# A change to a kernel

A Trainium2 kernel in raw Bass. Each change is traced through the code before it is run; then its result is given, and at the end why.

## The inputs

From the reference program:

~~~python
kernel_name = 'mk_decoder_postln_d1_seqx_r8_c645d6'
~~~

The reference program's inputs, by name, type and shape:

~~~text
x: float32 [32, 64, 256]
ctx_512: float32 [32, 64, 64]
L0_attn_w_q: float32 [256, 256]
L0_attn_w_k: float32 [256, 256]
L0_attn_w_v: float32 [256, 256]
L0_attn_w_o: float32 [256, 256]
L0_ffn_gate_w: float32 [8, 256]
L0_ffn_w1: float32 [8, 128, 256]
L0_ffn_w2: float32 [8, 256, 128]
L0_ffn_w3: float32 [8, 128, 256]
L0_ffn_ws1: float32 [128, 256]
L0_ffn_ws2: float32 [256, 128]
L0_ffn_ws3: float32 [128, 256]
~~~

## The kernel

This version passes the check below. Parts that the changes do not touch are left out, as marked.

~~~python
from contextlib import ExitStack
import concourse.bass as bass
import numpy as np
from concourse import mybir
F32 = mybir.dt.float32
F32R = mybir.dt.float32r
F16 = mybir.dt.float16
BF16 = mybir.dt.bfloat16
ALU = mybir.AluOpType
ACT = mybir.ActivationFunctionType
AX = mybir.AxisListType
RMAX = bass.bass_isa.ReduceOp.max
RADD = bass.bass_isa.ReduceOp.add
P = 128
SEQ = 64
HID = 256
KC = HID // P
NE = 8
NB = 5
SH = 16
SD = HID // SH
SP_ = SH // 2
XP = 16
XD = 8
EPS = 1e-5
QB = 127.0
MAGIC = 12582912.0
TINY = 1e-30
C_IDENT = 0
C_SELA = C_IDENT + P
C_SELB = C_SELA + SP_ * P
C_DUP = C_SELB + XP * P
C_COS = C_DUP + P
C_SIN = C_COS + SD
C_MASKA = C_SIN + SD
C_HALF = C_MASKA + 2
C_RANK = C_HALF + 2
C_END = C_RANK + NE
# ... lines 39 to 60 left out
    def __init__(self, base, shift=0):
        self.base, self.shift = base, shift
        self.later = not isinstance(base, int) or base > 0
def decoder_layer(nc, x, x_perm, ctx_in, wq, wk, wv, wo, gate, w1, w2, w3, ws1, ws2, ws3, const, out):
    ntiles = x.shape[0]
    with ExitStack() as stack:
        def sb(name, shape, dt=F32):
            return stack.enter_context(nc.sbuf_tensor(name, shape, dt))
        def bank(name):
            return stack.enter_context(nc.psum_tensor(name, [P, 512], F32))
        def sem(name):
            return stack.enter_context(nc.semaphore(name))
        rises = {}
        def sig(name, per=1):
            handle = sem(name)
            rises[name] = per
            return handle
        def at(t, handle, n):
            per = rises[handle.name]
            return t.base * per + (t.shift * per + n)
        cst = sb("cst", [P, C_END])
        ident = cst[:, C_IDENT:C_IDENT + P]
        ident16 = sb("ident16", [P, P], F16)
        identb = sb("identb", [P, P], BF16)
# ... lines 85 to 102 left out
        COLS = (2 * NE + 2) * P + NE
        w13 = sb("w13", [P, KC, COLS])
        w13h = sb("w13h", [P, KC, COLS], F32R)
        w13l = sb("w13l", [P, KC, COLS], F32R)
# ... lines 107 to 117 left out
        xq = sb("xq", [P, HID], BF16)
        xqT = sb("xqT", [P, KC, P], BF16)
# ... lines 120 to 126 left out
        ks = sb("ks", [P, SP_, 2, 2, SEQ], F16)
# ... lines 128 to 171 left out
        PA = [bank("PA0"), bank("PA1")]
        PB = [bank("PB0"), bank("PB1")]
        UP = [bank("UP0"), bank("UP1")]
        TR = bank("TR")
        ACC = bank("ACC")
        ld_att, ld_ffn, ld_cst = [sem(f"ld_att{k}") for k in range(4)], sem("ld_ffn"), sem("ld_cst")
        set_up = sem("set_up")
        cst16 = sem("cst16")
        wabs_ready, wsum_ready, wchain = sem("wabs_ready"), sem("wsum_ready"), sem("wchain")
        watt_ready, ffn_hi, ffn_lo = sem("watt_ready"), sem("ffn_hi"), sem("ffn_lo")
# ... lines 182 to 185 left out
        xqT_ps, xqT_ready = sig("xqT_ps"), sig("xqT_ready")
        rnd_ready, rnd2_ready = sig("rnd_ready"), sig("rnd2_ready")
        scales = sig("scales")
        qk_ps, rope_ready, rope_sum = sig("qk_ps", 2), sig("rope_ready", 2), sig("rope_sum")
        qk_hi, q_lo, k_lo = sig("qk_hi", 2), sig("q_lo"), sig("k_lo")
        v_ps, gvd_ready, v_ready = sig("v_ps"), sig("gvd_ready"), sig("v_ready")
        qs_ps, ks_ps, qs_ready = sig("qs_ps"), sig("ks_ps"), sig("qs_ready")
        ks_even, ks_odd = sig("ks_even"), sig("ks_odd")
        sA_ps, mA_done, mhA_ready, mpA_ready = sig("sA_ps", 2), sig("mA_done", 2), sig("mhA_ready"), sig("mpA_ready")
        mTA_ps, mTA_ready = sig("mTA_ps"), sig("mTA_ready")
        eA_ps, probsA_ready, oA_ps = sig("eA_ps", 2), sig("probsA_ready", 2), sig("oA_ps")
        rsA_ready, att_ready, quant2 = sig("rsA_ready"), sig("att_ready"), sig("quant2", 3)
        xq2_ready, xq2T_ps, xq2T_ready, wo_ps = sig("xq2_ready"), sig("xq2T_ps"), sig("xq2T_ready"), sig("wo_ps")
        resA_ready, bnA, varA_ready = sig("resA_ready"), sig("bnA"), sig("varA_ready")
# ... lines 200 to 203 left out
        vB_ready, x1_hi, x1_lo = sig("vB_ready"), sig("x1_hi"), sig("x1_lo")
# ... lines 205 to 209 left out
        bnB, varB_ready, epsB, powB, rstdB_ready, x2_ready = (sig("bnB"), sig("varB_ready"), sig("epsB"), sig("powB"), sig("rstdB_ready"),
                                                        sig("x2_ready"))
        xT_ps, xTh_ready, xTl_ready = sig("xT_ps"), sig("xTh_ready"), sig("xTl_ready")
# ... lines 213 to 215 left out
        hTh_ready, hTl_ready, down_ps = sig("hTh_ready", NB), sig("hTl_ready", NB), sig("down_ps", NB)
# ... lines 217 to 219 left out
        def settle(eng):
            if eng not in held:
                held[eng] = sem(f"held{len(held)}")
            eng.sem_inc(held[eng], 1)
        def chain(eng, t, handle):
            count = [0]
            def link(ins):
                count[0] += 1
                ins.then_inc(handle, 1)
                eng.wait_ge(handle, at(t, handle, count[0]))
            return link
        def twice(ap, n):
            return ap.rearrange("p (n o d) -> p n o d", n=n, o=1).broadcast_to([P, n, 2, 32])
        def each(ap, n, d):
            return ap.rearrange("p (n o) -> p n o", o=1).broadcast_to([P, n, d])
        def heads(ap, d):
            return ap.rearrange("p (h d) -> p h d", d=d)
        LEFT_HI, LEFT_LO = slice(0, 3, 2), slice(1, 4, 2)
        RIGHT_HI, RIGHT_LO = slice(0, 4, 3), slice(1, 3)
        def width(n):
            return P if n == 0 else 2 * P
        def run(eng, turn, after={}):
            def single(i):
                turn(*[Tile(i - k) if 0 <= i - k < ntiles else None for k in range(-1, 4)])
            for i in range(-1, 8):
                single(i)
                if i + 1 in after:
                    after[i + 1]()
            with eng.Fori(8, ntiles - 1) as i:
                turn(Tile(i, 1), Tile(i), Tile(i, -1), Tile(i, -2), Tile(i, -3))
            for i in range(ntiles - 1, ntiles + 3):
                single(i)
        def rows(dram, t):
            if isinstance(t.base, int):
                n = t.base + t.shift
                return dram[n:n + 1].rearrange("a p c -> (a p) c")
            return dram[bass.ds(t.base + t.shift, 1)].rearrange("a p c -> (a p) c")
        block = stack.enter_context(nc.Block())
        @block.sync
        def _(sp):
            sp.dma_start(cst[:], const).then_inc(ld_cst, 16)
            for n, w in enumerate((wq, wk, wv, wo)):
                sp.dma_start(watt[:, n], w).then_inc(ld_att[n], 16)
            def load_x(t):
                if t.later:
                    sp.wait_ge(rnd_ready, at(t, rnd_ready, 0))
                sp.dma_start(xin[:], rows(x, t)).then_inc(xin_ld, 16)
            def load_residual(t):
                if t.later:
                    sp.wait_ge(resA_ready, at(t, resA_ready, 0))
                sp.dma_start(xres[:], rows(x_perm, t)).then_inc(xres_ld, 16)
            def load_context(t):
                if t.later:
                    sp.wait_ge(c_ready, at(t, c_ready, 0))
                sp.dma_start(ctxt[:], rows(ctx_in, t)).then_inc(ctxt_ld, 16)
            def load_context_v(t):
                if t.later:
                    sp.wait_ge(vB_ready, at(t, vB_ready, 0))
                for half in range(2):
                    sp.dma_start(ctxd[half * SEQ:(half + 1) * SEQ],
                                 rows(ctx_in, t).rearrange("(b k) d -> k b d", b=2)).then_inc(ctxd_ld, 16)
            def store(t):
                sp.wait_ge(y_ready, at(t, y_ready, 1))
                sp.dma_start(rows(out, t), y[:]).then_inc(y_out, 16)
            load_x(Tile(0))
            load_residual(Tile(0))
            load_context(Tile(0))
            load_context_v(Tile(0))
            for kc in range(KC):
                view = w13[:, kc, 0:NE * 2 * P].rearrange("p (b m n) -> p b m n", b=NE // 2, m=2)
                for m, w in enumerate((w1, w3)):
                    sp.dma_start(view[:, :, m], w[kc].rearrange("p (b n) -> p b n", b=NE // 2)).then_inc(ld_ffn, 16)
                for m, w in enumerate((ws1, ws3)):
                    first = (2 * NE + m) * P
                    sp.dma_start(w13[:, kc, first:first + P], w[kc]).then_inc(ld_ffn, 16)
            sp.dma_start(w13[:, :, (2 * NE + 2) * P:], gate).then_inc(ld_ffn, 16)
            sp.dma_start(w2f[:, 0:NE], w2).then_inc(ld_ffn, 16)
            sp.dma_start(w2f[:, NE], ws2).then_inc(ld_ffn, 16)
            load_x(Tile(1))
            load_x(Tile(2))
            for n in (1, 2):
                load_context(Tile(n))
                load_residual(Tile(n))
                load_context_v(Tile(n))
                load_x(Tile(n + 2))
            with sp.Fori(3, ntiles - 2) as i:
                load_context(Tile(i))
                load_residual(Tile(i))
                store(Tile(i, -3))
                load_context_v(Tile(i))
                load_x(Tile(i, 2))
            for n in (ntiles - 2, ntiles - 1):
                load_context(Tile(n))
                load_residual(Tile(n))
                store(Tile(n - 3))
                load_context_v(Tile(n))
            for n in (3, 2, 1):
                store(Tile(ntiles - n))
            sp.wait_ge(y_out, 16 * ntiles)
        FFN_LOADS = 16 * (4 * KC + 3)
        @block.vector
        def _(dve):
            V = nc.vector
# ... lines 323 to 340 left out
            def wlink(ins):
                nonlocal links
                links += 1
                ins.then_inc(wchain, 1)
                dve.wait_ge(wchain, links)
# ... lines 346 to 348 left out
            def ternary(k):
                wlink(V.tensor_scalar(wround[:], watt[:, k].rearrange("p k n -> p (k n)"), winv[:, k:k + 1], MAGIC,
                                      ALU.mult, ALU.add))
                wlink(V.tensor_scalar(wround[:], wround[:], MAGIC, 1.0, ALU.subtract, ALU.min))
                wlink(V.tensor_scalar(dest[k], wround[:].rearrange("p (k n) -> p k n", k=KC), -1.0, None, ALU.max))
# ... lines 354 to 361 left out
            wlink(V.tensor_scalar(v_c[:], wscale[:, 2:3], 1.0 / QB, None, ALU.mult))
            V.tensor_scalar(o_c[:], wscale[:, 3:4], 1.0 / QB, None, ALU.mult).then_inc(watt_ready, 1)
            def ternary_v_o():
                ternary(2)
                ternary(3)
                dve.sem_inc(watt_ready, 1)
            def low_parts_w13(kc):
                dve.wait_ge(ffn_hi, kc + 1)
                V.tensor_tensor(w13l[:, kc], w13[:, kc], w13h[:, kc].bitcast(F32), ALU.subtract).then_inc(ffn_lo, 1)
            def sums(t, st, res, res_ready, bn):
                dve.wait_ge(res_ready, at(t, res_ready, 1))
                V.bn_stats(st[:, 0:6], res[:]).then_inc(bn, 1)
            def mean_variance(t, st, bn, var_ready):
                dve.wait_ge(bn, at(t, bn, 1))
                settle(dve)
                V.bn_aggr(st[:, 6:8], st[:, 0:6]).then_inc(var_ready, 1)
            def quantise(t):
                link = chain(dve, t, quant)
                dve.wait_ge(xin_ld, at(t, xin_ld, 16))
                link(V.tensor_reduce(ga[:, 0:1], xin[:], axis=AX.X, op=ALU.max, apply_absolute_value=True))
                if t.later:
                    dve.wait_ge(scales, at(t, scales, 0))
                V.tensor_scalar(ga[:, 1:2], ga[:, 0:1], EPS, None, ALU.add).then_inc(g_ready, 1)
                link(V.tensor_scalar(ga[:, 2:3], ga[:, 0:1], EPS, 1.0 / QB, ALU.add, ALU.mult))
                link(V.reciprocal(ga[:, 2:3], ga[:, 2:3]))
                if t.later:
                    dve.wait_ge(xq_ready, at(t, xq_ready, 0))
                V.tensor_scalar(rnd[:], xin[:], ga[:, 2:3], MAGIC, ALU.mult, ALU.add).then_inc(rnd_ready, 1)
# ... lines 390 to 396 left out
                                           in1=table.rearrange("p (o d) -> p o d", o=1).broadcast_to([P, 2 * SH, SD]),
                                           op0=ALU.mult, op1=ALU.mult).then_inc(rope_ready, 1)
            def mask_k(t):
                dve.wait_ge(ks_ps, at(t, ks_ps, 1))
                if t.later:
                    dve.wait_ge(eA_ps, at(t, eA_ps, 0))
                V.tensor_scalar(ks[:, :, :, 0].rearrange("p h b t -> p (h b) t"), heads(PA[1][:].bitcast(F16), SEQ),
                                cst[:, C_MASKA:C_MASKA + 1], None, ALU.mult).then_inc(ks_even, 1)
            def maxima_a(t):
                for k in range(2):
                    dve.wait_ge(sA_ps, at(t, sA_ps, k + 1))
                    V.tensor_reduce(mA[:, k * 8:k * 8 + 8], heads(PA[k][:], SEQ), axis=AX.X,
                                    op=ALU.max).then_inc(mA_done, 1)
            def high_maxima_a(t):
                dve.wait_ge(mA_done, at(t, mA_done, 2))
                if t.later:
                    dve.wait_ge(mTA_ps, at(t, mTA_ps, 0))
                V.tensor_copy(mpA[:, 0:SH], mA[:]).then_inc(mhA_ready, 1)
            def low_maxima_a(t):
                dve.wait_ge(mhA_ready, at(t, mhA_ready, 1))
                V.tensor_tensor(mpA[:, SH:2 * SH], mA[:], mpA[:, 0:SH], ALU.subtract).then_inc(mpA_ready, 1)
            def normalise_a(t):
                dve.wait_ge(oA_ps, at(t, oA_ps, 1))
# ... lines 420 to 447 left out
            def copy_context(t):
                dve.wait_ge(cs_ps, at(t, cs_ps, 1))
                if t.later:
                    dve.wait_ge(eB_ps, at(t, eB_ps, 0))
                V.tensor_copy(cs[:].rearrange("p c b h t -> p (c b h t)"), PB[1][:].bitcast(F16)).then_inc(cs_ready, 1)
            def maxima_b(t, ks_):
                for k in ks_:
                    dve.wait_ge(sB_ps, at(t, sB_ps, k + 1))
                    V.tensor_reduce(mB[:, k * 8:k * 8 + 8], heads(PB[k % 2][:], SEQ), axis=AX.X,
                                    op=ALU.max).then_inc(mB_done, 1)
            def high_maxima_b(t):
                dve.wait_ge(mB_done, at(t, mB_done, 4))
                if t.later:
                    dve.wait_ge(mTB_ps, at(t, mTB_ps, 0))
                V.tensor_copy(mpB[:, 0:2 * XP], mB[:]).then_inc(mhB_ready, 1)
            def low_maxima_b(t):
                dve.wait_ge(mhB_ready, at(t, mhB_ready, 1))
                V.tensor_tensor(mpB[:, 2 * XP:4 * XP], mB[:], mpB[:, 0:2 * XP], ALU.subtract).then_inc(mpB_ready, 1)
# ... lines 466 to 474 left out
            def x_low(t):
                dve.wait_ge(xTh_ready, at(t, xTh_ready, 1))
                V.tensor_tensor(xTl[:], TR[:, 0:HID].rearrange("p (k t) -> p k t", k=KC), xTh[:].bitcast(F32),
                                ALU.subtract).then_inc(xTl_ready, 1)
# ... lines 479 to 499 left out
            def gated(t, n):
                w, k = width(n), n % 2
                dve.wait_ge(th_ready, at(t, th_ready, n + 1))
                V.scalar_tensor_tensor(out=ug[:, k, 0:w], in0=th[:, k, 0:w], scalar=1.0, in1=UP[k][:, 0:w],
                                       op0=ALU.add, op1=ALU.mult).then_inc(u_ready, 1)
# ... lines 505 to 520 left out
            def h_low(t, n):
                w, k = width(n), n % 2
                dve.wait_ge(hTh_ready, at(t, hTh_ready, n + 1))
                V.tensor_tensor(hTl[:, k, 0:w], TR[:, 0:w], hTh[:, k, 0:w].bitcast(F32),
                                ALU.subtract).then_inc(hTl_ready, 1)
# ... lines 526 to 531 left out
            def turn(n, a, b, c, d):
# ... lines 533 to 592 left out
                    gated(c, 4)
                    times_up(c, 4)
                    h_low(c, 3)
                if n:
                    quantise(n)
            dve.wait_ge(ld_cst, 16)
            dve.wait_ge(cst16, 1)
            run(dve, turn, {0: ternary_v_o, 1: lambda: low_parts_w13(0), 2: lambda: low_parts_w13(1)})
        @block.scalar
        def _(act):
            S = nc.scalar
            act.wait_ge(ld_cst, 16)
            S.copy(ident16[:], ident)
            S.copy(identb[:], ident)
            S.copy(selA[:], cst[:, C_SELA:C_SELB])
            S.copy(selB[:], cst[:, C_SELB:C_DUP]).then_inc(cst16, 1)
            def high_parts():
                act.wait_ge(ld_ffn, FFN_LOADS)
                for kc in range(KC):
                    S.copy(w13h[:, kc], w13[:, kc]).then_inc(ffn_hi, 1)
                S.copy(w2h[:], w2f[:]).then_inc(ffn_hi, 1)
            def normalise(dst, res, st):
                return S.activation(dst, res, ACT.Identity, scale=st[:, 8:9], bias=st[:, 10:11])
            def round_x(t):
                act.wait_ge(rnd_ready, at(t, rnd_ready, 1))
                if t.later:
                    act.wait_ge(xqT_ps, at(t, xqT_ps, 0))
                S.activation(xq[:], rnd[:], ACT.Copy, bias=-MAGIC).then_inc(xq_ready, 1)
            def round_att(t):
                act.wait_ge(rnd2_ready, at(t, rnd2_ready, 1))
                if t.later:
                    act.wait_ge(xq2T_ps, at(t, xq2T_ps, 0))
                S.activation(xq2[:], rnd2[:], ACT.Copy, bias=-MAGIC).then_inc(xq2_ready, 1)
            def copy_xqT(t):
                act.wait_ge(xqT_ps, at(t, xqT_ps, 1))
                if t.later:
                    act.wait_ge(v_ps, at(t, v_ps, 0))
                S.copy(xqT[:], PA[0][:, 0:P].bitcast(BF16).rearrange("p (k t) -> p k t", k=KC)).then_inc(xqT_ready, 1)
            def qk_high(t):
                act.wait_ge(rope_sum, at(t, rope_sum, 1))
                if t.later:
                    act.wait_ge(ks_ps, at(t, ks_ps, 0))
                S.copy(qk_parts[:, 0:SP_, LEFT_HI], twice(rope[:, 0:HID], SP_)).then_inc(qk_hi, 1)
                S.copy(qk_parts[:, SP_:2 * SP_, RIGHT_HI], twice(rope[:, HID:2 * HID], SP_)).then_inc(qk_hi, 1)
            def v_heads(t):
                act.wait_ge(v_ps, at(t, v_ps, 1))
                S.copy(gvd[:], PA[1][:, 0:2]).then_inc(gvd_ready, 1)
                act.wait_ge(gvd_ready, at(t, gvd_ready, 1))
                if t.later:
# ... lines 642 to 647 left out
                last.then_inc(v_ready, 1)
            def copy_stacks_a(t):
                act.wait_ge(qs_ps, at(t, qs_ps, 1))
                if t.later:
                    act.wait_ge(eA_ps, at(t, eA_ps, 0))
                S.copy(qs[:], heads(PA[0][:].bitcast(F16), P)).then_inc(qs_ready, 1)
                act.wait_ge(ks_even, at(t, ks_even, 1))
                S.activation(ks[:, :, :, 1].rearrange("p h b t -> p (h b) t"), heads(PA[1][:].bitcast(F16), SEQ), ACT.Copy,
                             scale=cst[:, C_MASKA + 1:C_MASKA + 2]).then_inc(ks_odd, 1)
            def copy_maxima_a(t):
                act.wait_ge(mTA_ps, at(t, mTA_ps, 1))
                if t.later:
                    act.wait_ge(eA_ps, at(t, eA_ps, 0))
                S.copy(mTA[:], PA[0][:, 0:P // 2].bitcast(BF16)).then_inc(mTA_ready, 1)
            def exp_a(t):
                if t.later:
                    act.wait_ge(oA_ps, at(t, oA_ps, 0))
                for k in range(2):
                    act.wait_ge(eA_ps, at(t, eA_ps, k + 1))
                    S.activation(probsA[:, 4 * k:4 * k + 4].rearrange("p h t -> p (h t)"), PA[k][:], ACT.Exp,
                                 scale=ga[:, 5:6]).then_inc(probsA_ready, 1)
            def copy_xq2T(t):
                act.wait_ge(xq2T_ps, at(t, xq2T_ps, 1))
                if t.later:
                    act.wait_ge(wo_ps, at(t, wo_ps, 0))
                S.copy(xq2T[:], TR[:, 0:P].bitcast(BF16).rearrange("p (k t) -> p k t", k=KC)).then_inc(xq2T_ready, 1)
            def norm_a(t):
                act.wait_ge(rstdA_ready, at(t, rstdA_ready, 1))
# ... lines 676 to 681 left out
            def copy_stacks_b(t):
                act.wait_ge(xs_ps, at(t, xs_ps, 1))
                if t.later:
                    act.wait_ge(eB_ps, at(t, eB_ps, 0))
                S.copy(xs[:], heads(PB[0][:].bitcast(F16), P)).then_inc(xs_ready, 1)
            def copy_maxima_b(t):
                act.wait_ge(mTB_ps, at(t, mTB_ps, 1))
                if t.later:
                    act.wait_ge(eB_ps, at(t, eB_ps, 0))
                S.copy(mTB[:], PB[0][:, 0:P // 2].bitcast(BF16)).then_inc(mTB_ready, 1)
# ... lines 692 to 698 left out
            def x_high(t):
                act.wait_ge(xT_ps, at(t, xT_ps, 1))
                if t.later:
                    act.wait_ge(up_ps, at(t, up_ps, 0))
                S.copy(xTh[:], TR[:, 0:HID].rearrange("p (k t) -> p k t", k=KC)).then_inc(xTh_ready, 1)
# ... lines 704 to 709 left out
            def norm_c(t):
                act.wait_ge(rstdC_ready, at(t, rstdC_ready, 1))
                if t.later:
                    act.wait_ge(y_out, at(t, y_out, 0))
                normalise(y[:], resC[:], stC).then_inc(y_ready, 1)
            def gate_tanh(t):
                act.wait_ge(up_ps, at(t, up_ps, 1))
                if t.later:
                    act.wait_ge(s_ready, at(t, s_ready, 0))
                S.activation(tanh_g[:], UP[0][:, 2 * P:2 * P + NE], ACT.Tanh, scale=0.5).then_inc(gate_th, 1)
# ... lines 720 to 737 left out
            def turn(n, a, b, c, d):
                if a:
                    copy_xqT(a)
                if d:
                    h_high(d, 4)
                if a:
                    v_heads(a)
                    qk_high(a)
                if b:
                    copy_xq2T(b)
                if c:
                    norm_b(c)
                    x_high(c)
                if b:
                    norm_a(b)
                if a:
                    copy_stacks_a(a)
                if c:
                    gate_tanh(c)
                    tanh_up(c, 0)
                if b:
                    copy_stacks_b(b)
                if d:
                    norm_c(d)
                if c:
                    tanh_up(c, 1)
                    h_high(c, 0)
                    tanh_up(c, 2)
                if a:
                    copy_maxima_a(a)
                if c:
                    h_high(c, 1)
                if a:
                    exp_a(a)
                if c:
                    tanh_up(c, 3)
                if b:
                    copy_maxima_b(b)
                if c:
                    h_high(c, 2)
                if b:
                    exp_b(b, (0, 1))
                if c:
                    tanh_up(c, 4)
                    h_high(c, 3)
                if b:
                    exp_b(b, (2, 3))
                if a:
                    round_att(a)
                if n:
                    round_x(n)
            run(act, turn, {1: high_parts})
        @block.gpsimd
        def _(pool):
            G = nc.gpsimd
            pool.wait_ge(wabs_ready, 4)
            G.partition_all_reduce(wsum[:], wabs[:], P, RADD).then_inc(wsum_ready, 1)
            pool.wait_ge(wsum_ready, 1)
            pool.wait_ge(set_up, 2)
            def low_parts_w2(experts):
                pool.wait_ge(ffn_hi, KC + 1)
                G.tensor_tensor(w2l[:, experts], w2f[:, experts], w2h[:, experts].bitcast(F32), ALU.subtract).then_inc(w2_lo, 1)
            def rstd(t, var_ready, st, eps_added, powered, rstd_ready):
                pool.wait_ge(var_ready, at(t, var_ready, 1))
                settle(pool)
                G.tensor_scalar(st[:, 9:10], st[:, 6:7], -1.0, None, ALU.mult)
                G.tensor_scalar(st[:, 7:8], st[:, 7:8], EPS, None, ALU.add).then_inc(eps_added, 1)
                pool.wait_ge(eps_added, at(t, eps_added, 1))
                G.tensor_tensor(st[:, 8:9], st[:, 7:8], neghalf[:], ALU.pow).then_inc(powered, 1)
                pool.wait_ge(powered, at(t, powered, 1))
                G.tensor_tensor(st[:, 10:11], st[:, 9:10], st[:, 8:9], ALU.mult).then_inc(rstd_ready, 1)
            def largest_g(t):
                pool.wait_ge(g_ready, at(t, g_ready, 1))
                if t.later:
                    pool.wait_ge(scales, at(t, scales, 0))
                settle(pool)
                G.partition_all_reduce(gall[:], ga[:, 1:2], P, RMAX).then_inc(gall_ready, 1)
                pool.wait_ge(gall_ready, at(t, gall_ready, 1))
# ... lines 816 to 832 left out
            def q_low(t):
                pool.wait_ge(qk_hi, at(t, qk_hi, 1))
                G.tensor_tensor(qk_parts[:, 0:SP_, LEFT_LO], twice(rope[:, 0:HID], SP_), qk_parts[:, 0:SP_, LEFT_HI],
                                ALU.subtract).then_inc(q_lo, 1)
            def k_low(t):
                pool.wait_ge(qk_hi, at(t, qk_hi, 2))
                G.tensor_tensor(qk_parts[:, SP_:2 * SP_, RIGHT_LO], twice(rope[:, HID:2 * HID], SP_),
                                qk_parts[:, SP_:2 * SP_, RIGHT_HI], ALU.subtract).then_inc(k_lo, 1)
# ... lines 841 to 880 left out
            def x1_low(t):
                pool.wait_ge(x1_hi, at(t, x1_hi, 1))
                G.tensor_tensor(x_parts[:, :, LEFT_LO], twice(x1[:], 8), x_parts[:, :, LEFT_HI],
                                ALU.subtract).then_inc(x1_lo, 1)
# ... lines 885 to 889 left out
            def turn(n, a, b, c, d):
                if a:
                    token_scales(a)
                    add_rope(a)
                if c:
                    residual_b(c)
                if a:
                    q_low(a)
                    k_low(a)
                if b:
                    context_parts(b)
                if c:
                    rstd(c, varB_ready, stB, epsB, powB, rstdB_ready)
                if b:
                    rstd(b, varA_ready, stA, epsA, powA, rstdA_ready)
                    x1_low(b)
                    context_v(b)
                if d:
                    rstd(d, varC_ready, stC, epsC, powC, rstdC_ready)
                if a:
                    largest_c(a)
                if n:
                    largest_g(n)
            pool.wait_ge(watt_ready, 1)
            run(pool, turn, {1: lambda: low_parts_w2(slice(0, NE // 2)), 2: lambda: low_parts_w2(slice(NE // 2, NE + 1))})
        @block.tensor
        def _(pe):
            T = nc.tensor
            pe.wait_ge(cst16, 1)
            pe.wait_ge(set_up, 2)
            pe.wait_ge(watt_ready, 1)
            def transpose_xq(t):
                pe.wait_ge(xq_ready, at(t, xq_ready, 1))
                if t.later:
                    pe.wait_ge(att_ready, at(t, att_ready, 0))
                for k in range(KC):
                    last = T.transpose(PA[0][:, 0:P].bitcast(BF16)[:, k * P:(k + 1) * P], xq[:, k * P:(k + 1) * P], identb[:])
                last.then_inc(xqT_ps, 1)
            def project_qk(t):
                pe.wait_ge(xqT_ready, at(t, xqT_ready, 1))
                for n, w in enumerate((wqk, wqk_rot)):
                    for k in range(KC):
                        last = T.matmul(PA[n][:], xqT[:, k], w[:, k], start=(k == 0), stop=(k == KC - 1))
                    last.then_inc(qk_ps, 1)
            def project_v(t):
                pe.wait_ge(rope_ready, at(t, rope_ready, 2))
                for b in range(2):
                    for h in range(2):
                        for k in range(KC):
                            T.matmul(PA[0][h * SEQ:(h + 1) * SEQ, b * P:(b + 1) * P], xqT[:, k, b * SEQ:(b + 1) * SEQ],
                                     wv_t[:, k].rearrange("p (h two d) -> p h two d", two=2, d=SD)[:, :, h],
                                     start=(k == 0), stop=(k == KC - 1))
                pe.wait_ge(scales, at(t, scales, 1))
                T.matmul(PA[1][:, 0:2], dup, gv[:], start=True, stop=True).then_inc(v_ps, 1)
            def stack_a(t):
                pe.wait_ge(q_lo, at(t, q_lo, 1))
                pe.wait_ge(k_lo, at(t, k_lo, 1))
                pe.wait_ge(v_ready, at(t, v_ready, 1))
                for pair in range(SP_):
                    last = T.transpose(PA[1][:].bitcast(F16)[:, pair * P:(pair + 1) * P],
                                       qk_parts[:, SP_ + pair].rearrange("p a d -> p (a d)"), ident16[:])
                last.then_inc(ks_ps, 1)
                for pair in range(SP_):
                    last = T.transpose(PA[0][:].bitcast(F16)[:, pair * P:(pair + 1) * P],
                                       qk_parts[:, pair].rearrange("p a d -> p (a d)"), ident16[:])
                last.then_inc(qs_ps, 1)
            def scores_a(t):
                pe.wait_ge(qs_ready, at(t, qs_ready, 1))
                pe.wait_ge(ks_odd, at(t, ks_odd, 1))
                for pair in range(SP_):
                    for b in range(2):
                        first = pair % 4 * P
                        last = T.matmul(PA[pair // 4][b * SEQ:(b + 1) * SEQ, first:first + P],
                                        qs[:, pair, b * SEQ:(b + 1) * SEQ], ks[:, pair, b].rearrange("p h t -> p (h t)"),
                                        start=True, stop=True)
                    if pair % 4 == 3:
                        last.then_inc(sA_ps, 1)
            def transpose_maxima_a(t):
                pe.wait_ge(mpA_ready, at(t, mpA_ready, 1))
                T.transpose(PA[0][:, 0:P // 2].bitcast(BF16), mpA[:], identb[:]).then_inc(mTA_ps, 1)
            def exponents_a(t):
                pe.wait_ge(mTA_ready, at(t, mTA_ready, 1))
                for pair in range(SP_):
                    first = pair % 4 * P
                    T.matmul(PA[pair // 4][:, first:first + P], selA[:, pair * P:(pair + 1) * P], mTA[:],
                             start=True, stop=False)
                    for b in range(2):
                        last = T.matmul(PA[pair // 4][:, first + b * SEQ:first + (b + 1) * SEQ],
                                        ks[:, pair, b].rearrange("p h t -> p (h t)"), qs[:, pair, b * SEQ:(b + 1) * SEQ],
                                        start=False, stop=(b == 1))
                    if pair % 4 == 3:
                        last.then_inc(eA_ps, 1)
            def attend_a(t):
                pe.wait_ge(probsA_ready, at(t, probsA_ready, 2))
                for pair in range(SP_):
                    first = pair * 2 * (SD + 1)
                    for b in range(2):
                        last = T.matmul(PA[0][b * SEQ:(b + 1) * SEQ, first:first + 2 * (SD + 1)],
                                        probsA[:, pair, b * SEQ:(b + 1) * SEQ],
                                        vA[:, b, pair].rearrange("p h d -> p (h d)"), start=True, stop=True)
                last.then_inc(oA_ps, 1)
            def transpose_xq2(t, older):
                pe.wait_ge(xq2_ready, at(t, xq2_ready, 1))
                if older:
                    pe.wait_ge(hTl_ready, at(older, hTl_ready, NB))
                for k in range(KC):
                    last = T.transpose(TR[:, 0:P].bitcast(BF16)[:, k * P:(k + 1) * P], xq2[:, k * P:(k + 1) * P], identb[:])
                last.then_inc(xq2T_ps, 1)
            def project_out(t):
                pe.wait_ge(xq2T_ready, at(t, xq2T_ready, 1))
                for k in range(KC):
                    last = T.matmul(TR[:, 0:HID], xq2T[:, k], wo_t[:, k], start=(k == 0), stop=(k == KC - 1))
                last.then_inc(wo_ps, 1)
            def stack_context(t):
                pe.wait_ge(c_ready, at(t, c_ready, 1))
                if t.later:
                    pe.wait_ge(probsB_ready, at(t, probsB_ready, 0))
# ... lines 1007 to 1020 left out
            def scores_b(t, banks):
                if 0 in banks:
                    pe.wait_ge(xs_ready, at(t, xs_ready, 1))
                    pe.wait_ge(cs_ready, at(t, cs_ready, 1))
                for n in banks:
                    if n >= 2:
                        pe.wait_ge(mB_done, at(t, mB_done, n - 1))
                    for cg in (2 * n, 2 * n + 1):
                        first = cg % 2 * 4 * SEQ
                        for b in range(2):
                            last = T.matmul(PB[n % 2][b * SEQ:(b + 1) * SEQ, first:first + 4 * SEQ],
                                            xs[:, cg, b * SEQ:(b + 1) * SEQ], cs[:, cg // 4, b].rearrange("p h t -> p (h t)"),
                                            start=True, stop=True)
                    last.then_inc(sB_ps, 1)
            def transpose_maxima_b(t):
                pe.wait_ge(mpB_ready, at(t, mpB_ready, 1))
                T.transpose(PB[0][:, 0:P // 2].bitcast(BF16), mpB[:], identb[:]).then_inc(mTB_ps, 1)
            def exponents_b(t, banks):
                if 0 in banks:
                    pe.wait_ge(mTB_ready, at(t, mTB_ready, 1))
                for n in banks:
                    if n >= 2:
                        pe.wait_ge(probsB_ready, at(t, probsB_ready, n - 1))
                    for hp in range(4 * n, 4 * n + 4):
                        c, cg, half = hp // 8, hp // 2, hp % 2
                        first = hp % 4 * P
                        T.matmul(PB[n % 2][:, first:first + P], selB[:, hp * P:(hp + 1) * P], mTB[:], start=True, stop=False)
                        for b in range(2):
                            last = T.matmul(PB[n % 2][:, first + b * SEQ:first + (b + 1) * SEQ],
                                            cs[:, c, b, 2 * half:2 * half + 2].rearrange("p h t -> p (h t)"),
                                            xs[:, cg, b * SEQ:(b + 1) * SEQ], start=False, stop=(b == 1))
                    last.then_inc(eB_ps, 1)
            def attend_b(t):
                pe.wait_ge(probsB_ready, at(t, probsB_ready, 4))
                pe.wait_ge(vB_ready, at(t, vB_ready, 1))
                for hp in range(XP):
                    first = hp * 2 * (XD + 1)
                    for b in range(2):
                        last = T.matmul(PB[0][b * SEQ:(b + 1) * SEQ, first:first + 2 * (XD + 1)],
                                        probsB[:, hp, b * SEQ:(b + 1) * SEQ],
                                        vB[:, b, hp // 8 * 2 + hp % 2].rearrange("p h d -> p (h d)"),
                                        start=True, stop=True)
                last.then_inc(oB_ps, 1)
            parts = [(a, w, k) for a, w in ((xTh, 0), (xTl, 0), (xTh, 1)) for k in range(KC)]
            def transpose_x2(t, younger, older):
                pe.wait_ge(x2_ready, at(t, x2_ready, 1))
                if younger:
                    pe.wait_ge(resA_ready, at(younger, resA_ready, 1))
                elif older:
                    pe.wait_ge(hTl_ready, at(older, hTl_ready, NB))
                for k in range(KC):
                    last = T.transpose(TR[:, k * P:(k + 1) * P], x2[:, k * P:(k + 1) * P], ident)
                last.then_inc(xT_ps, 1)
            def up(t, m):
                first, w_ = (4 * (m - 1) * P, 4 * P) if m else (2 * NE * P, 2 * P + NE)
                if m == 0:
                    pe.wait_ge(ffn_lo, KC)
                    pe.wait_ge(xTl_ready, at(t, xTl_ready, 1))
                if t.later or m >= 2:
                    pe.wait_ge(h_ready, at(t, h_ready, max(m - 1, 0)))
                for n, (a, w, k) in enumerate(parts):
                    last = T.matmul(UP[m % 2][:, 0:w_], a[:, k], (w13h, w13l)[w][:, k, first:first + w_],
                                    start=(n == 0), stop=(n == 5))
                last.then_inc(up_ps, 1)
            def transpose_h(t, m):
                pe.wait_ge(h_ready, at(t, h_ready, m + 1))
                if m:
                    pe.wait_ge(hTl_ready, at(t, hTl_ready, m))
                for e in range(width(m) // P):
                    last = T.transpose(TR[:, e * P:(e + 1) * P], hh[:, m % 2, e * P:(e + 1) * P], ident)
                last.then_inc(hT_ps, 1)
            def down(t, m):
                pe.wait_ge(hTl_ready, at(t, hTl_ready, m + 1))
                if m == 0:
                    pe.wait_ge(w2_lo, 2)
                if m == 0 and t.later:
                    pe.wait_ge(resC_ready, at(t, resC_ready, 0))
                for e in range(width(m) // P):
                    ex = 2 * (m - 1) + e if m else NE
                    for n, (a, w) in enumerate(((hTh, w2h), (hTl, w2h), (hTh, w2l))):
                        last = T.matmul(ACC[:, 0:HID], a[:, m % 2, e * P:(e + 1) * P], w[:, ex],
                                        start=(m == 0 and n == 0), stop=(m == NB - 1 and e == 1 and n == 2))
                last.then_inc(down_ps, 1)
            def turn(n, a, b, c, d):
                if a:
                    transpose_xq(a)
                if d:
                    down(d, 3)
                if a:
                    project_qk(a)
                if d:
                    transpose_h(d, 4)
                if c:
                    attend_b(c)
                if d:
                    down(d, 4)
                if a:
                    project_v(a)
                if b:
                    transpose_xq2(b, d)
                    project_out(b)
                if c:
                    transpose_x2(c, b, d)
                if a:
                    stack_a(a)
                if c:
                    up(c, 0)
                    up(c, 1)
                if b:
                    stack_context(b)
                    stack_x1(b)
                if a:
                    scores_a(a)
                if c:
                    transpose_h(c, 0)
                if b:
                    scores_b(b, (0, 1))
                if c:
                    down(c, 0)
                    up(c, 2)
                if a:
                    transpose_maxima_a(a)
                if b:
                    scores_b(b, (2, 3))
                if c:
                    transpose_h(c, 1)
                if a:
                    exponents_a(a)
                if c:
                    down(c, 1)
                    up(c, 3)
                if b:
                    transpose_maxima_b(b)
                if c:
                    transpose_h(c, 2)
                if a:
                    attend_a(a)
                if b:
                    exponents_b(b, (0, 1))
                if c:
                    down(c, 2)
                    up(c, 4)
                    transpose_h(c, 3)
                if b:
                    exponents_b(b, (2, 3))
            def weights_v_o():
                pe.wait_ge(watt_ready, 2)
            run(pe, turn, {0: weights_v_o})
def kernel(x, ctx_512, L0_attn_w_q, L0_attn_w_k, L0_attn_w_v, L0_attn_w_o, L0_ffn_gate_w, L0_ffn_w1, L0_ffn_w2,
# ... lines 1170 to 1172 left out
    def chunks(w):
        w = np.asarray(w)
        return w.T.reshape(KC, P, w.shape[0]).transpose(1, 0, 2)
    def experts(w):
        w = np.asarray(w)
        return w.transpose(2, 0, 1).reshape(KC, P, -1)
# ... lines 1179 to 1195 left out
    args = [nc.dram_tensor(k, v.shape, mybir.dt.from_np(v.dtype), kind="ExternalInput").ap() for k, v in arrays.items()]
    shape = arrays["x"].shape
    out = nc.dram_tensor("out", shape, F32, kind="ExternalOutput").ap()
# ... lines 1199 to 1202 left out
~~~

## The check

Each version is built for the chip and then run in the instruction-level simulator with its race detector on. The run must end, and the outputs must be finite and agree with the reference within bounds. A version can fail by a data race, a semaphore race, a deadlock, NaN or inf, wrong values, a read of memory that it has not written, or a refusal by the build. The simulator fills memory that was never written with NaN and refuses most reads of bytes that still belong to an earlier tile. The race detector takes semaphore waits and drains, with what follows from them, as order. Queue order serves between TensorE's matmuls and transposes, except in the row-tile case below; on another engine it does not order a compute instruction's write after an earlier compute instruction's read, whatever the distance. It also counts as data races, when nothing orders them, two engines on one PSUM bank and 32-partition quadrant, reads included; two matmuls from different row tiles of one tiling mode into one bank and quadrant; and two Pool instructions in which different Q7 cores both read or both write the same 16 partitions, the cores being counted from each operand's start partition. A wait on an engine's compute instruction covers its earlier compute instructions. Most reads of SBUF or PSUM bytes last written under another tensor's name are refused, padding included.

## Change 1, to the kernel above

~~~diff
--- before.py
+++ after.py
@@ -190,7 +190,7 @@
         qk_hi, q_lo, k_lo = sig("qk_hi", 2), sig("q_lo"), sig("k_lo")
         v_ps, gvd_ready, v_ready = sig("v_ps"), sig("gvd_ready"), sig("v_ready")
         qs_ps, ks_ps, qs_ready = sig("qs_ps"), sig("ks_ps"), sig("qs_ready")
-        ks_even, ks_odd = sig("ks_even"), sig("ks_odd")
+        ks_ready = sig("ks_ready")
         sA_ps, mA_done, mhA_ready, mpA_ready = sig("sA_ps", 2), sig("mA_done", 2), sig("mhA_ready"), sig("mpA_ready")
         mTA_ps, mTA_ready = sig("mTA_ps"), sig("mTA_ready")
         eA_ps, probsA_ready, oA_ps = sig("eA_ps", 2), sig("probsA_ready", 2), sig("oA_ps")
@@ -257,9 +257,9 @@
         block = stack.enter_context(nc.Block())
         @block.sync
         def _(sp):
-            sp.dma_start(cst[:], const).then_inc(ld_cst, 16)
             for n, w in enumerate((wq, wk, wv, wo)):
                 sp.dma_start(watt[:, n], w).then_inc(ld_att[n], 16)
+            sp.dma_start(cst[:], const).then_inc(ld_cst, 16)
             def load_x(t):
                 if t.later:
                     sp.wait_ge(rnd_ready, at(t, rnd_ready, 0))
@@ -365,9 +365,10 @@
                 ternary(2)
                 ternary(3)
                 dve.sem_inc(watt_ready, 1)
-            def low_parts_w13(kc):
-                dve.wait_ge(ffn_hi, kc + 1)
-                V.tensor_tensor(w13l[:, kc], w13[:, kc], w13h[:, kc].bitcast(F32), ALU.subtract).then_inc(ffn_lo, 1)
+            def low_parts_w13():
+                for kc in range(KC):
+                    dve.wait_ge(ffn_hi, kc + 1)
+                    V.tensor_tensor(w13l[:, kc], w13[:, kc], w13h[:, kc].bitcast(F32), ALU.subtract).then_inc(ffn_lo, 1)
             def sums(t, st, res, res_ready, bn):
                 dve.wait_ge(res_ready, at(t, res_ready, 1))
                 V.bn_stats(st[:, 0:6], res[:]).then_inc(bn, 1)
@@ -400,8 +401,10 @@
                 dve.wait_ge(ks_ps, at(t, ks_ps, 1))
                 if t.later:
                     dve.wait_ge(eA_ps, at(t, eA_ps, 0))
-                V.tensor_scalar(ks[:, :, :, 0].rearrange("p h b t -> p (h b) t"), heads(PA[1][:].bitcast(F16), SEQ),
-                                cst[:, C_MASKA:C_MASKA + 1], None, ALU.mult).then_inc(ks_even, 1)
+                for h in range(2):
+                    last = V.tensor_scalar(ks[:, :, :, h].rearrange("p h b t -> p (h b) t"), heads(PA[1][:].bitcast(F16), SEQ),
+                                           cst[:, C_MASKA + h:C_MASKA + h + 1], None, ALU.mult)
+                last.then_inc(ks_ready, 1)
             def maxima_a(t):
                 for k in range(2):
                     dve.wait_ge(sA_ps, at(t, sA_ps, k + 1))
@@ -596,8 +599,7 @@
                 if n:
                     quantise(n)
             dve.wait_ge(ld_cst, 16)
-            dve.wait_ge(cst16, 1)
-            run(dve, turn, {0: ternary_v_o, 1: lambda: low_parts_w13(0), 2: lambda: low_parts_w13(1)})
+            run(dve, turn, {0: ternary_v_o, 1: low_parts_w13})
         @block.scalar
         def _(act):
             S = nc.scalar
@@ -606,10 +608,11 @@
             S.copy(identb[:], ident)
             S.copy(selA[:], cst[:, C_SELA:C_SELB])
             S.copy(selB[:], cst[:, C_SELB:C_DUP]).then_inc(cst16, 1)
-            def high_parts():
+            def high_parts_w13():
                 act.wait_ge(ld_ffn, FFN_LOADS)
                 for kc in range(KC):
                     S.copy(w13h[:, kc], w13[:, kc]).then_inc(ffn_hi, 1)
+            def high_parts_w2():
                 S.copy(w2h[:], w2f[:]).then_inc(ffn_hi, 1)
             def normalise(dst, res, st):
                 return S.activation(dst, res, ACT.Identity, scale=st[:, 8:9], bias=st[:, 10:11])
@@ -627,7 +630,7 @@
                 act.wait_ge(xqT_ps, at(t, xqT_ps, 1))
                 if t.later:
                     act.wait_ge(v_ps, at(t, v_ps, 0))
-                S.copy(xqT[:], PA[0][:, 0:P].bitcast(BF16).rearrange("p (k t) -> p k t", k=KC)).then_inc(xqT_ready, 1)
+                S.copy(xqT[:], TR[:, 0:P].bitcast(BF16).rearrange("p (k t) -> p k t", k=KC)).then_inc(xqT_ready, 1)
             def qk_high(t):
                 act.wait_ge(rope_sum, at(t, rope_sum, 1))
                 if t.later:
@@ -651,9 +654,6 @@
                 if t.later:
                     act.wait_ge(eA_ps, at(t, eA_ps, 0))
                 S.copy(qs[:], heads(PA[0][:].bitcast(F16), P)).then_inc(qs_ready, 1)
-                act.wait_ge(ks_even, at(t, ks_even, 1))
-                S.activation(ks[:, :, :, 1].rearrange("p h b t -> p (h b) t"), heads(PA[1][:].bitcast(F16), SEQ), ACT.Copy,
-                             scale=cst[:, C_MASKA + 1:C_MASKA + 2]).then_inc(ks_odd, 1)
             def copy_maxima_a(t):
                 act.wait_ge(mTA_ps, at(t, mTA_ps, 1))
                 if t.later:
@@ -786,7 +786,7 @@
                     round_att(a)
                 if n:
                     round_x(n)
-            run(act, turn, {1: high_parts})
+            run(act, turn, {1: high_parts_w13, 2: high_parts_w2})
         @block.gpsimd
         def _(pool):
             G = nc.gpsimd
@@ -911,22 +911,27 @@
                 if n:
                     largest_g(n)
             pool.wait_ge(watt_ready, 1)
-            run(pool, turn, {1: lambda: low_parts_w2(slice(0, NE // 2)), 2: lambda: low_parts_w2(slice(NE // 2, NE + 1))})
+            run(pool, turn, {2: lambda: low_parts_w2(slice(0, NE // 2)), 3: lambda: low_parts_w2(slice(NE // 2, NE + 1))})
         @block.tensor
         def _(pe):
             T = nc.tensor
             pe.wait_ge(cst16, 1)
             pe.wait_ge(set_up, 2)
             pe.wait_ge(watt_ready, 1)
-            def transpose_xq(t):
+            def reader(*readers):
+                return next((r for r in readers if r[1]), None)
+            def transpose_xq(t, last_reader):
                 pe.wait_ge(xq_ready, at(t, xq_ready, 1))
-                if t.later:
-                    pe.wait_ge(att_ready, at(t, att_ready, 0))
+                if last_reader:
+                    handle, tile, n = last_reader
+                    pe.wait_ge(handle, at(tile, handle, n))
                 for k in range(KC):
-                    last = T.transpose(PA[0][:, 0:P].bitcast(BF16)[:, k * P:(k + 1) * P], xq[:, k * P:(k + 1) * P], identb[:])
+                    last = T.transpose(TR[:, 0:P].bitcast(BF16)[:, k * P:(k + 1) * P], xq[:, k * P:(k + 1) * P], identb[:])
                 last.then_inc(xqT_ps, 1)
             def project_qk(t):
                 pe.wait_ge(xqT_ready, at(t, xqT_ready, 1))
+                if t.later:
+                    pe.wait_ge(att_ready, at(t, att_ready, 0))
                 for n, w in enumerate((wqk, wqk_rot)):
                     for k in range(KC):
                         last = T.matmul(PA[n][:], xqT[:, k], w[:, k], start=(k == 0), stop=(k == KC - 1))
@@ -955,7 +960,7 @@
                 last.then_inc(qs_ps, 1)
             def scores_a(t):
                 pe.wait_ge(qs_ready, at(t, qs_ready, 1))
-                pe.wait_ge(ks_odd, at(t, ks_odd, 1))
+                pe.wait_ge(ks_ready, at(t, ks_ready, 1))
                 for pair in range(SP_):
                     for b in range(2):
                         first = pair % 4 * P
@@ -988,15 +993,19 @@
                                         probsA[:, pair, b * SEQ:(b + 1) * SEQ],
                                         vA[:, b, pair].rearrange("p h d -> p (h d)"), start=True, stop=True)
                 last.then_inc(oA_ps, 1)
-            def transpose_xq2(t, older):
+            def transpose_xq2(t, last_reader):
                 pe.wait_ge(xq2_ready, at(t, xq2_ready, 1))
-                if older:
-                    pe.wait_ge(hTl_ready, at(older, hTl_ready, NB))
+                if last_reader:
+                    handle, tile, n = last_reader
+                    pe.wait_ge(handle, at(tile, handle, n))
                 for k in range(KC):
                     last = T.transpose(TR[:, 0:P].bitcast(BF16)[:, k * P:(k + 1) * P], xq2[:, k * P:(k + 1) * P], identb[:])
                 last.then_inc(xq2T_ps, 1)
-            def project_out(t):
+            def project_out(t, last_reader):
                 pe.wait_ge(xq2T_ready, at(t, xq2T_ready, 1))
+                if last_reader:
+                    handle, tile, n = last_reader
+                    pe.wait_ge(handle, at(tile, handle, n))
                 for k in range(KC):
                     last = T.matmul(TR[:, 0:HID], xq2T[:, k], wo_t[:, k], start=(k == 0), stop=(k == KC - 1))
                 last.then_inc(wo_ps, 1)
@@ -1062,12 +1071,11 @@
                                         start=True, stop=True)
                 last.then_inc(oB_ps, 1)
             parts = [(a, w, k) for a, w in ((xTh, 0), (xTl, 0), (xTh, 1)) for k in range(KC)]
-            def transpose_x2(t, younger, older):
+            def transpose_x2(t, last_reader):
                 pe.wait_ge(x2_ready, at(t, x2_ready, 1))
-                if younger:
-                    pe.wait_ge(resA_ready, at(younger, resA_ready, 1))
-                elif older:
-                    pe.wait_ge(hTl_ready, at(older, hTl_ready, NB))
+                if last_reader:
+                    handle, tile, n = last_reader
+                    pe.wait_ge(handle, at(tile, handle, n))
                 for k in range(KC):
                     last = T.transpose(TR[:, k * P:(k + 1) * P], x2[:, k * P:(k + 1) * P], ident)
                 last.then_inc(xT_ps, 1)
@@ -1082,10 +1090,11 @@
                     last = T.matmul(UP[m % 2][:, 0:w_], a[:, k], (w13h, w13l)[w][:, k, first:first + w_],
                                     start=(n == 0), stop=(n == 5))
                 last.then_inc(up_ps, 1)
-            def transpose_h(t, m):
+            def transpose_h(t, m, last_reader):
                 pe.wait_ge(h_ready, at(t, h_ready, m + 1))
-                if m:
-                    pe.wait_ge(hTl_ready, at(t, hTl_ready, m))
+                if last_reader:
+                    handle, tile, n = last_reader
+                    pe.wait_ge(handle, at(tile, handle, n))
                 for e in range(width(m) // P):
                     last = T.transpose(TR[:, e * P:(e + 1) * P], hh[:, m % 2, e * P:(e + 1) * P], ident)
                 last.then_inc(hT_ps, 1)
@@ -1103,13 +1112,13 @@
                 last.then_inc(down_ps, 1)
             def turn(n, a, b, c, d):
                 if a:
-                    transpose_xq(a)
+                    transpose_xq(a, None)
                 if d:
                     down(d, 3)
                 if a:
                     project_qk(a)
                 if d:
-                    transpose_h(d, 4)
+                    transpose_h(d, 4, None)
                 if c:
                     attend_b(c)
                 if d:
@@ -1117,10 +1126,10 @@
                 if a:
                     project_v(a)
                 if b:
-                    transpose_xq2(b, d)
-                    project_out(b)
-                if c:
-                    transpose_x2(c, b, d)
+                    transpose_xq2(b, None)
+                    project_out(b, None)
+                if c:
+                    transpose_x2(c, None)
                 if a:
                     stack_a(a)
                 if c:
@@ -1132,7 +1141,7 @@
                 if a:
                     scores_a(a)
                 if c:
-                    transpose_h(c, 0)
+                    transpose_h(c, 0, None)
                 if b:
                     scores_b(b, (0, 1))
                 if c:
@@ -1143,7 +1152,7 @@
                 if b:
                     scores_b(b, (2, 3))
                 if c:
-                    transpose_h(c, 1)
+                    transpose_h(c, 1, None)
                 if a:
                     exponents_a(a)
                 if c:
@@ -1152,7 +1161,7 @@
                 if b:
                     transpose_maxima_b(b)
                 if c:
-                    transpose_h(c, 2)
+                    transpose_h(c, 2, None)
                 if a:
                     attend_a(a)
                 if b:
@@ -1160,7 +1169,7 @@
                 if c:
                     down(c, 2)
                     up(c, 4)
-                    transpose_h(c, 3)
+                    transpose_h(c, 3, None)
                 if b:
                     exponents_b(b, (2, 3))
             def weights_v_o():
~~~

### Trace

1. The hunks in order.
- Semaphores `ks_even` and `ks_odd` become a single `ks_ready`, one rise per tile.
- SP: the `cst` load moves behind the four `watt` loads.
- DVE: `low_parts_w13` now does both kc in one call, as the after-1 hook.
- DVE: `mask_k` writes both halves of `ks` from PA[1]; only the second instruction increments `ks_ready`.
- DVE: the wait on `cst16` before `run` goes.
- ACT: `high_parts` is split into hooks 1 and 2.
- ACT: `copy_xqT` reads TR instead of PA[0].
- ACT: `copy_stacks_a` loses its `ks` copy.
- Pool: the `low_parts_w2` hooks move to 2 and 3.
- PE: `transpose_xq` writes TR, and `project_qk` takes the `att_ready` wait. `transpose_xq`, `transpose_xq2`, `project_out`, `transpose_x2` and `transpose_h` take a `last_reader`, and every call passes `None`. `reader` is defined and not called.

2. Semaphore rename. `scores_a` waits `ks_ready` at t+1, and `mask_k` gives one rise per tile. The second `tensor_scalar` follows the first on DVE, and a wait on an engine's compute instruction covers its earlier compute instructions, so both halves are covered. The two write disjoint `ks[..., 0]` and `ks[..., 1]`. Closed.

3. `ks` against earlier readers: `mask_k` waits `eA_ps` at t+0, that is, 2t rises, both exponent banks of tile t-1. `scores_a` of t-1 is earlier on PE. PA[1] is then overwritten by `scores_a` (pairs 4..7) only after `ks_ready`. ACT reads PA[0] in `copy_stacks_a` while DVE reads PA[1]: different banks. Closed.

4. Load order: consumers of `cst` wait on `ld_cst` 16, directly or through a signal of an engine that did, and `watt` has its own semaphores. DVE setup lines are partly left out, so an early use of `cst` there cannot be examined; the constant load only moved in issue order and each semaphore is separate. Removed `cst16` wait on DVE: the printed DVE code reads `cst` (F32), not ident16/identb/selA/selB, and `ld_cst` still precedes `run`. Closed on printed lines.

5. w13 and w2 hooks: `ffn_hi` rises 1, 2 in hook 1 and 3 in hook 2. `low_parts_w13` waits 1 and 2; Pool waits KC+1 = 3. Could the hooks deadlock? `run` calls hook k after single(k-1). ACT hook 2 follows single(1), in which tile 0 is `b`. Tile 0 is `c` in single(2), where PE `up` waits `ffn_lo` 2 and `down` waits `w2_lo` 2. Pool's second half comes in hook 3, after single(2). Pool's single(2) has `residual_b(c)`, `rstd(c, varB...)`, and `rstd(b, ...)` for tile 1, `context_parts`, `token_scales(a)` for tile 2, `largest_c`, `largest_g(n)`. PE in single(2) reaches `down(c, 0)` after `scores_b(b,(0,1))` and stalls until `w2_lo` is 2.

6. Does anything in Pool's single(2) need PE work past that `down(c,0)`? `largest_g(3)` needs `g_ready` from DVE `quantise(3)`, which sits at the end of DVE's turn, after `h_low(c, 3)`. `h_low(c,3)` waits `hTh_ready` 4, from ACT `h_high(c,3)`, which needs `transpose_h(c,3)` on PE, which follows `down(c,0)` in PE order. So Pool's `largest_g(3)`, needing DVE quantise of tile 3, comes before Pool's hook 3, which raises the second `w2_lo`, which PE needs to pass `down(c,0)` and reach `transpose_h(c,3)`. Is this a real cycle?

7. Check the tile indices. `run`: `turn(*[Tile(i-k) for k in range(-1,4)])`, so n = i+1, a = i, b = i-1, c = i-2, d = i-3. single(-1): n = 0. single(0): a = 0. single(1): b = 0. single(2): c = 0. After single(i) hook i+1 fires: hook 0 after single(-1), hook 1 after single(0), hook 2 after single(1), hook 3 after single(2). The indices in step 5 hold: c first appears in i = 2, and Pool's hook 3 is after i = 2. In the version before, hooks 1 and 2 both ran before single(2).

8. The links, quoted.
- PE: `down(t, 0)` has `pe.wait_ge(w2_lo, 2)` at m == 0. `w2_lo` rises only by `.then_inc(w2_lo, 1)` in `low_parts_w2`, one per hook as far as printed.
- Pool: turn i=2 ends with `if n: largest_g(n)`, n = 3, `pool.wait_ge(g_ready, at(t, g_ready, 1))`, that is, 4.
- DVE: the printed end of its turn is `gated(c, 4)`, `times_up(c, 4)`, `h_low(c, 3)`, then `quantise(n)`, whose `.then_inc(g_ready, 1)` is the fourth.
- DVE: `gated(c,4)` waits `th_ready` 5, from ACT `tanh_up(c,4)`, which needs PE `up(c,4)`, after `down(c,0)`.
- DVE: `h_low(c,3)` waits `hTh_ready` 4, from `transpose_h(c,3)`.
So PE waits Pool, Pool waits DVE, DVE waits ACT and PE. `largest_c(a)` of tile 2 would likely stall too, its lines being partly unseen. The cycle holds on every schedule, unless `ntiles` is so small that tile 3 is absent; `run` calls single up to 7 and a Fori from 8, so tile 3 exists.

9. TR without waits. TR is shared by `transpose_xq`, `transpose_xq2`, `project_out`, `transpose_x2`, `transpose_h`, and read by ACT and DVE. Does anything else order `transpose_xq2` after `copy_xqT`? `project_qk` waits `xqT_ready`: that closes that pair. `transpose_x2(c, None)` follows `project_out(b)` with no wait on `resA_ready`; DVE's or Pool's residual read of TR (GpSimd cannot touch PSUM) is unordered except by `x2_ready` of tile c, a different tile. `transpose_x2` first runs in single(2), c = 0, b = 1: `x2_ready` of tile 0 comes from ACT `norm_b(c)`, whose relation to `residual_a` of tile 1 is in left-out lines. A write over TR while DVE reads it would be a race.

10. Other TR pairs. `transpose_h(c,1)` follows `down(c,0)`, which waits `hTl_ready` 1, so DVE's read of m=0 is done, and ACT's read precedes it by `hTh_ready`. Likewise for 2 and 3 by `down(c,1)`, `down(c,2)`. `transpose_h(c,0)` follows `up(c,0)`, which waits `xTl_ready`. `transpose_h(d,4)` follows `down(d,3)`, waiting `hTl_ready` 4, and `project_qk`'s `xqT_ready`. `transpose_xq(a)` comes at turn start while `h_low(d,3)`, in the previous turn, may still be reading TR: `transpose_h(d,3)` was the last TR write, `down(d,3)` comes after `transpose_xq`. The guard there is `xq_ready`, from ACT `round_x(n)`, which waits `rnd_ready`, from DVE `quantise(n)`, placed after `h_low(c,3)` on DVE. A wait covers earlier instructions, so it closes. `transpose_xq2(b)` follows `down(d,4)`, waiting `hTl_ready` 5. `project_out` follows `xq2T_ready`. Only the `transpose_x2` over `project_out` pair remains open.

11. Ranking. The open race at `transpose_x2(c, None)` in turn 2 sits in PE order before `down(c,0)`. It depends on the unseen order of `residual_a`, `norm_b` and `residual_b`. If DVE's printed `x2_ready` path is independent of `resA_ready` of tile 1, the detector meets it in single(2) before the stall. The cycle of step 8, however, is certain from printed lines, and a deadlock may also stop the simulation outright. The forecast is a hang: PE at `w2_lo >= 2`, Pool in its turn 2 before hook 3, DVE at tile 0's gated `up` work; a race on TR is the second possibility.

Verdict before the run: it deadlocks (chance of passing: 3 in 100).

### Result

The version failed with a data race.

~~~text
PsumBankConflict: PSUM bank conflict (core 0): PE WRITE(TR) and the earlier DVE READ(TR) both use PSUM bank 6, partitions 0-31, and nothing orders them: the earlier instruction is DVE instruction #101 and engine PE is only synchronized with DVE instructions through #100.
Prior Instruction I-365 : DVE TensorScalarPtr wait:S[x1_hi]>=1 out=[dt.float32@resA_set:[[256, 128], [1, 256]]] in=[dt.float32@TR_set:[[512, 128], [1, 256]], dt.float32@ga_set+10:[[12, 128], [1, 1]], dt.float32@xres_set:[[256, 128], [1, 256]]] op0=AluOpType.mult reverse0=False op1=AluOpType.add reverse1=False apply_transpose=False is_tensor_scalar_addr=False is_scalar_tensor_tensor=True is_tensor_tensor_scan=False negate_second_output=False  update:S[resA_ready]++1
Current Instruction I-4062 :  PE Matmult wait:S[x2_ready]>=1 out=[dt.float32@TR_set:[[512, 128], [1, 128]]] in=[dt.float32@cst_set:[[3372, 128], [1, 128]], dt.float32@x2_set:[[256, 128], [1, 128]]] start_tensor_calc=True stop_tensor_calc=True is_transpose=True tile_size=(128, 128) tile_position=(0, 0) 
~~~

## Trying a fix

Step 9 found this pair: PE instruction I-4062, `transpose_x2` of tile 0, overwrites TR while DVE #101, which raises `resA_ready`, is ordered only through #100. The call's `None` dropped that wait. Steps 6 to 8 found a second fault, Pool's hook 3, also mended.

~~~diff
--- before.py
+++ after.py
@@ -912,5 +912,5 @@
                     largest_g(n)
             pool.wait_ge(watt_ready, 1)
-            run(pool, turn, {2: lambda: low_parts_w2(slice(0, NE // 2)), 3: lambda: low_parts_w2(slice(NE // 2, NE + 1))})
+            run(pool, turn, {2: lambda: [low_parts_w2(e) for e in (slice(0, NE // 2), slice(NE // 2, NE + 1))]})
         @block.tensor
         def _(pe):
@@ -1130,5 +1130,5 @@
                     project_out(b, None)
                 if c:
-                    transpose_x2(c, None)
+                    transpose_x2(c, reader((resA_ready, b, 1)))
                 if a:
                     stack_a(a)
~~~

The wait on `resA_ready` of tile b orders the TR read before the transpose; without b, `down(d, 4)` already covers the last reader. Both `w2_lo` rises now precede Pool's turn 2, and `ffn_hi` 3 comes from ACT before its own turn 2, so neither engine closes a cycle. The other `None` calls have covering waits. The removed DVE wait on `cst16` and left-out lines remain the risk. Chance of passing: 87 in 100.

The patched version passed the check.

The pass confirms that, with both edits in, no race or stall remains that the check sees; the patched version was not run on a chip. It cures the fault. The two hunks ran only together, so the Pool hunk is not proven alone. `transpose_x2` again waits for the read of TR, as before the change. Pool no longer spreads its two `w2` parts over two hooks. The calls that keep `None` leave their arguments idle.

## Why change 1 failed

The deciding rule comes from the check: two engines on one PSUM bank and quadrant need an order between them, and here the wait on `x2_ready` of tile c does not cover the DVE read for tile b. The passing kernel had it in `pe.wait_ge(resA_ready, at(younger, resA_ready, 1))`.

A run on a chip can go wrong as well. The Trainium skill's PSUM page says such overlap raises `PSUM_COLLISION` and corrupts reads, and an early transpose would also replace the projection. Not run on a chip.

The trace in hindsight. Step 11 went wrong. Step 9 had named the right write and read, and step 10 left only that pair open. Step 11 said the race "sits in PE order before `down(c,0)`", yet put the hang first because "The cycle of step 8, however, is certain from printed lines". A certain later stall does not come before an earlier unordered access. The printed diff showed the removed `if younger:` wait, with only another tile's signal left between `project_out` and `transpose_x2`. Step 9's mention of a Pool read is idle, as its own parenthesis says: GpSimd cannot touch PSUM. Step 11's "printed `x2_ready` path" on DVE is not printed: the instruction that raises `x2_ready` is in left-out lines.

The cycle of steps 6 to 8 stands, but no run showed it, as the race stopped the simulation earlier. The patched version lacks it: both rises of `w2_lo` now come in Pool's hook 2, before the turn in which tile 0 reaches `down`.

To carry over. When a change removes a wait on a shared PSUM bank's last reader, check for each consecutive pair of writers that some wait, direct or through other engines, still covers the read between them. Then compare the positions of any faults in the issuing engine's program before ranking a later deadlock first.
